# A change to a kernel

A Trainium2 kernel in Tile. Each change is traced through the code before it is run; then its result is given, and at the end why.

## The inputs

From the reference program:

~~~python
kernel_name = 'mk_macaron_d1_jaxref_r2_6da5e8'
~~~

The reference program's inputs, by name, type and shape:

~~~text
L0_attn_x: float32 [8, 1024, 512]
L0_attn_Wq: float32 [512, 512]
L0_attn_bq: float32 [512]
L0_attn_Wk: float32 [512, 512]
L0_attn_bk: float32 [512]
L0_attn_Wv: float32 [512, 512]
L0_attn_bv: float32 [512]
L0_attn_Wo: float32 [512, 512]
L0_attn_bo: float32 [512]
L0_ffn_w_router: float32 [512, 32]
L0_ffn_w_gate: float32 [32, 512, 512]
L0_ffn_w_up: float32 [32, 512, 512]
L0_ffn_w_down: float32 [32, 512, 512]
~~~

## The kernel

This version passes the check below. Parts that the changes do not touch are left out, as marked.

~~~python
import math
from contextlib import ExitStack
import numpy as np
import concourse.bass as bass
import concourse.tile as tile
from concourse import mybir
from concourse._compat import with_exitstack
from concourse.bass_types import dram_disjoint_views
from concourse.masks import make_identity, make_upper_triangular
F32 = mybir.dt.float32
I32 = mybir.dt.int32
BF16 = mybir.dt.bfloat16
AF = mybir.ActivationFunctionType
ALU = mybir.AluOpType
AX = mybir.AxisListType
PSUM = bass.MemoryType.PSUM
DRAM = bass.MemoryType.DRAM
P = 128
NHEAD = 16
HD = 32
EPS = 1e-5
CAPACITY_FACTOR = 1.25
G = 8
WAIT, PE, DVE = "wait", "pe", "dve"
def at_once(steps):
    while True:
        try:
            next(steps)
        except StopIteration as end:
            return end.value
class Block:
    def __init__(self, nc, tc, T, D, E, F):
        self.nc, self.tc = nc, tc
        self.T, self.D, self.E, self.F = T, D, E, F
        self.NT, self.KD, self.KF = T // P, D // P, F // P
        self.C = int(math.ceil(CAPACITY_FACTOR * T / E))
        self.NB = -(-self.C // P)
# ... lines 38 to 43 stand in the diff
        make_identity(nc, self.ident)
        self.before = pool.tile([P, P], F32, name="before")
        make_upper_triangular(nc, self.before, val=1.0, diag=False)
        self.ones = pool.tile([P, P], F32, name="ones")
        nc.vector.memset(self.ones, 1.0)
        self.rev = pool.tile([P, G, self.E], F32, name="rev")
        nc.gpsimd.iota(
            self.rev, pattern=[[0, G], [-1, self.E]], base=self.E, channel_multiplier=0,
            allow_small_or_imprecise_dtypes=True,
        )
        self.token = pool.tile([P, self.NT], F32, name="token")
# ... lines 55 to 58 left out
        self.w_router = pool.tile([P, self.KD, self.E], F32, name="w_router")
        nc.sync.dma_start(self.w_router, w_router.rearrange("(k p) e -> p k e", p=P))
        self.fold = pool.tile([P, self.E], F32, name="fold")
        nc.vector.tensor_copy(self.fold, self.ident[:, 0 : self.E])
        for k in range(1, P // self.E):
            nc.vector.tensor_tensor(
                self.fold, self.fold, self.ident[:, k * self.E : (k + 1) * self.E], ALU.add
# ... lines 66 to 68 left out
    def stats(self, pool, mv, x):
        st = pool.tile([P, 6], F32, tag="bnst", bufs=4, name="st")
        self.nc.vector.bn_stats(st, x)
        self.nc.vector.bn_aggr(mv, st)
    def normalizing(self, pool, mv):
        nc, G = self.nc, mv.shape[1]
        r, n, r2, n2 = (
            pool.tile([P, G], F32, tag=name, name=name) for name in ("rstd", "nmr", "r2", "n2")
        )
        nc.vector.tensor_scalar(r, mv[:, :, 1], EPS, None, ALU.add)
        nc.gpsimd.tensor_tensor(r, r, self.power[:, 0:G], ALU.pow)
        yield WAIT, 2
        nc.vector.scalar_tensor_tensor(n, mv[:, :, 0], -1.0, r, ALU.mult, ALU.mult)
        nc.vector.tensor_scalar(r2, r, 0.5, 1.0, ALU.mult, ALU.add)
        nc.vector.tensor_scalar(n2, n, 0.5, None, ALU.mult)
        return r, n, r2, n2
    def normalize(self, h, x, by, j):
        r, n, _, _ = by
# ... lines 87 to 92 stand in the diff
            out, x, r2[at, j : j + 1], n2[at, j : j + 1], ALU.mult, ALU.add
        )
    def transposed(self, psum, tag, out, x):
# ... lines 96 to 108 stand in the diff
        for k in range(KD):
            nc.tensor.matmul(
                pl[k * E : (k + 1) * E, :], self.w_router[:, k, :], xT[:, k, :],
# ... lines 112 to 118 stand in the diff
        for j in range(4):
# ... lines 120 to 126 stand in the diff
        rev = self.rev[:, 0:G, :]
        def wide(name):
            return pool.tile([P, G, E], F32, tag=name, bufs=1, name=name)
        def narrow(name, dtype=F32):
            return pool.tile([P, G], dtype, tag=name, bufs=2, name=name)
        def over_e(x):
            return x.unsqueeze(2).to_broadcast([P, G, E])
        token = self.token[:, t0 : t0 + G]
        ex, oh = wide("ex"), wide("oh")
        mx, se, m = narrow("mx"), narrow("se"), narrow("m")
        row = pool.tile([P, G, 2], F32, tag="row", name="row")
        yield DVE, 1.5
        nc.vector.tensor_reduce(mx, lg, AX.X, ALU.max)
        nc.vector.tensor_tensor(ex, lg, over_e(mx), ALU.subtract)
        nc.scalar.activation(ex, ex, AF.Exp)
        nc.vector.tensor_tensor(lg, lg, over_e(mx), ALU.is_equal)
        nc.vector.tensor_tensor(lg, lg, rev, ALU.mult)
        yield DVE, 1.6
        nc.vector.tensor_reduce(m, lg, AX.X, ALU.max)
        nc.vector.tensor_tensor(oh, rev, over_e(m), ALU.is_equal)
        run = pool.tile([P, G + 1, E], F32, tag="run", bufs=2, name="run")
        nc.vector.tensor_copy(run[:, 0, :], carry)
        for j in range(G):
            nc.vector.tensor_tensor(run[:, j + 1, :], run[:, j, :], oh[:, j, :], ALU.add)
        yield WAIT, 1
        yield PE, 1.2
        pp = psum.tile([P, G, E], F32, tag=tag, name="pp")
        nc.tensor.matmul(
            pp.rearrange("p g e -> p (g e)"), self.before,
            oh.rearrange("p g e -> p (g e)"), start=True, stop=False,
        )
        nc.tensor.matmul(
            pp.rearrange("p g e -> p (g e)"), self.ones,
            run[:, 0:G, :].rearrange("p g e -> p (g e)"), start=False, stop=True,
        )
        nc.vector.tensor_tensor(lg, pp, oh, ALU.mult)
        yield DVE, 1.2
        nc.vector.tensor_reduce(se, ex, AX.X, ALU.add)
        nc.vector.reciprocal(se, se)
        nc.vector.tensor_scalar(row[:, :, 1], se, 0.5, None, ALU.mult)
        nc.vector.tensor_copy(row[:, :, 0], token)
        pos, ok, s, u = narrow("pos"), narrow("ok"), narrow("s"), narrow("u")
        slot = narrow("slot", I32)
        nc.vector.tensor_reduce(pos, lg, AX.X, ALU.add)
        yield DVE, 2.0
        nc.vector.scalar_tensor_tensor(s, m, float(-P), pos, ALU.mult, ALU.add)
        for i in range(1, self.NB):
            nc.vector.tensor_scalar(
                u, pos, float(i * P), float((E - 1) * P), ALU.is_ge, ALU.mult
            )
            nc.vector.tensor_tensor(s, s, u, ALU.add)
        nc.vector.tensor_scalar(ok, pos, float(C), None, ALU.is_lt)
        nc.vector.tensor_scalar(s, s, float(E * P - self.NS), None, ALU.add)
        nc.vector.tensor_tensor(s, s, token, ALU.subtract)
# ... lines 181 to 191 left out
    def experts(self, table, src, dst, w_gate, w_up, w_down):
        nc, tc, C, KD, KF, D, E, T = self.nc, self.tc, self.C, self.KD, self.KF, self.D, self.E, self.T
        NB, n, half = self.NB, self.last, self.D // 2
        parts = [(i, min(P, C - i)) for i in range(0, C, P)]
        wide = dram_disjoint_views(dst, E * NB)
        with (
            tc.tile_pool(name="et", bufs=1) as tp,
            tc.tile_pool(name="ew", bufs=2) as wp,
            tc.tile_pool(name="ea", bufs=2) as ap,
            tc.tile_pool(name="eps", bufs=2, space=PSUM) as ps,
        ):
            R = NB * E
            rows = tp.tile([R, P, 2], F32, name="slots")
            nc.sync.dma_start(rows, table[0 : self.NS, :].rearrange("(r s) c -> r s c", s=P))
            nc.vector.tensor_copy(rows[R - E : R, n:P, :], rows[R - E : R, 0:n, :])
            at = [tp.tile([P, R], F32, name=f"at{i}") for i in range(2)]
            for i in range(2):
                pt = ps.tile([P, R], F32, tag="tp", name="pt")
# ... lines 210 to 220 left out
            for e in range(E):
# ... lines 222 to 227 left out
                mv = ap.tile([P, NB, 2], F32, tag="mv", name="mv")
# ... lines 229 to 236 left out
                by = at_once(self.normalizing(ap, mv))
# ... lines 238 to 242 left out
                rest = ap.tile([P, half], F32, tag="rest", name="rest")
# ... lines 244 to 249 left out
                for k in range(KD):
                    tp_ = ps.tile([P, C], F32, tag="tp", name="tp")
                    for i, (a, m) in enumerate(parts):
                        nc.tensor.transpose(
                            tp_[:, a : a + m], b[:m, i, k * P : (k + 1) * P],
                            self.ident[:m, :m],
# ... lines 256 to 258 left out
                for f in range(KF):
                    gp = ps.tile([P, C], F32, tag="gp", name="gp")
                    up = ps.tile([P, C], F32, tag="up", name="up")
                    for acc, w in ((gp, wg), (up, wu)):
                        for k in range(KD):
                            nc.tensor.matmul(
                                acc, w[:, k, f * P : (f + 1) * P], bT[:, k, :],
                                start=(k == 0), stop=(k == KD - 1),
# ... lines 267 to 269 left out
                    nc.vector.tensor_tensor(a[:, f, :], sg, up, ALU.mult)
                for i in range(NB):
                    yp = ps.tile([P, D], F32, tag="yp", name="yp")
                    ys = ap.tile([P, D], F32, tag="ys", bufs=3, name="ys")
                    gate = gates[:, i * E + e : i * E + e + 1]
                    index = go[:, i * E + e : i * E + e + 1]
                    to = wide[e * NB + i]
                    if i < NB - 1:
# ... lines 278 to 282 left out
                        nc.vector.scalar_tensor_tensor(
                            ys, yp, gate, x[:, i, :], ALU.mult, ALU.add
                        )
                    else:
                        for f in range(KF):
                            for c in range(2):
                                nc.tensor.matmul(
                                    yp[c * n : (c + 1) * n, 0:half], a[:, f, i * P : C],
                                    wd[:, f, c * half : (c + 1) * half],
                                    start=(f == 0), stop=(f == KF - 1),
                                )
                        ys = ys[:, 0:half]
                        nc.vector.scalar_tensor_tensor(
                            ys, yp[:, 0:half], gate, rest, ALU.mult, ALU.add
                        )
                        to = to.rearrange("t (c d) -> (t c) d", c=2)
                    nc.gpsimd.indirect_dma_start(
                        out=to, out_offset=bass.IndirectOffsetOnAxis(ap=index, axis=0),
                        in_=ys, in_offset=None, bounds_check=to.shape[0] - 1, oob_is_err=False,
                    )
class Attention:
    SLOTS = 16
    def __init__(self, s, L, B, x1, x2, out, table, inverse, zero, weights, biases, cos, sin):
        self.s, self.nc, self.tc = s, s.nc, s.tc
        self.L, self.B, self.LT, self.KD = L, B, L // P, s.KD
        self.x1, self.x2, self.out, self.table, self.carry = x1, x2, out, table, zero
# ... lines 309 to 320 stand in the diff
        self.advance(entry)
    def queue(self, entry):
        self.tasks.insert(sum(other[3] <= entry[3] for other in self.tasks), entry)
    def product(self):
        if entry := self.ready(PE):
            self.tasks.remove(entry)
            self.queue(entry)
            self.advance(entry)
    def advance(self, entry):
        try:
            kind, n = next(entry[0])
        except StopIteration:
            self.tasks.remove(entry)
            return
        entry[1:3] = (kind, self.now + n) if kind == WAIT else (kind, n)
    def ready(self, kind):
        for entry in self.tasks:
# ... lines 338 to 345 stand in the diff
                    self.advance(entry)
                elif entry[1] == DVE and self.credit >= entry[2]:
                    self.credit -= entry[2]
                    self.advance(entry)
                else:
                    break
    def finish(self):
        while self.tasks:
            self.now += 1
            self.step(100)
            while self.ready(PE):
                self.product()
    def group(self):
        try:
# ... lines 360 to 392 stand in the diff
        with (
            tc.tile_pool(name="bw", bufs=1) as wp,
            tc.tile_pool(name="b", bufs=2) as pool,
            tc.tile_pool(name="bps", bufs=1, space=PSUM) as psum,
        ):
# ... lines 398 to 403 stand in the diff
                self.load_qk(0, 0)
                for f in self.project(0, 0):
                    at_once(f())
                    self.now += 1
                    self.step(100)
                self.finish()
# ... lines 410 to 462 stand in the diff
        nc, s, KD, L = self.nc, self.s, self.KD, self.L
        D = s.D
        bq, bk, bv, bo = self.biases
        self.cs = wp.tile([P, L], F32, name="cs")
        self.sn = wp.tile([P, L], F32, name="sn")
        nc.sync.dma_start(self.cs, self.cos)
        nc.sync.dma_start(self.sn, self.sin)
        self.bias = wp.tile([P, 3, KD], F32, name="bias")
        for i, a in enumerate((bq, bk, bv)):
            nc.sync.dma_start(self.bias[:, i, :], a)
        self.scale = 1.0 / math.sqrt(HD)
        nc.vector.tensor_scalar(
            self.bias[:, 0, :], self.bias[:, 0, :], self.scale, None, ALU.mult
        )
        self.ident16 = wp.tile([P, P], BF16, name="ident16")
        nc.vector.tensor_copy(self.ident16, s.ident)
        self.ones16 = wp.tile([P, P], BF16, name="ones16")
        nc.vector.memset(self.ones16, 1.0)
# ... lines 481 to 489 stand in the diff
            nc.vector.tensor_copy(wide, self.bias[:, 2, k : k + 1].to_broadcast([P, P]))
            nc.tensor.matmul(
                pb, wide, self.w_vo[:, k, :], start=(k == 0), stop=(k == KD - 1)
            )
        nc.vector.tensor_tensor(bo_, bo_, pb, ALU.add)
        self.bo16 = wp.tile([P, D], BF16, name="bo16")
        nc.vector.memset(self.bo16, 0.0)
        piece = self.pool.tile([P, D], BF16, tag="piece", bufs=1, name="piece")
        for i in range(3):
            nc.vector.tensor_copy(piece, bo_)
# ... lines 500 to 512 stand in the diff
        xs = []
        for j in range(4):
            t = b * self.LT + half * 4 + j
            x = pool.tile([P, D], F32, tag="xt", bufs=4, name="xt")
            nc.sync.dma_start(x, self.x1[t * P : (t + 1) * P, :])
            xs.append(x)
        yield WAIT, 1
        since = self.now
        mv = pool.tile([P, 4, 2], F32, tag="mv", name="mv")
        for j, x in enumerate(xs):
            yield DVE, 0.9
# ... lines 524 to 542 stand in the diff
        for which in range(2):
            self.nc.sync.dma_start(
                w[:, which, :, :],
                self.weights[which][:, c * P : (c + 1) * P].rearrange("(k p) e -> p k e", p=P),
            )
        self.w_qk[b, c] = w
    def project(self, b, c):
        nc, pool, KD = self.nc, self.pool, self.KD
        if b == self.B:
# ... lines 552 to 585 stand in the diff
            a, m, z = h * HD, h * HD + half, (h + 1) * HD
            nc.sync.dma_start(rot[a:m, :], raw[m:z, :])
            nc.sync.dma_start(rot[m:z, :], raw[a:m, :])
# ... lines 589 to 605 stand in the diff
                    if k == KD // 2:
                        yield
                    nc.tensor.matmul(
# ... lines 609 to 767 stand in the diff
                for c in range(KD):
# ... lines 769 to 781 stand in the diff
        yield DVE, 0.9
# ... lines 783 to 816 stand in the diff
    w_router, w_gate, w_up, w_down, cos, sin, out,
):
    nc = tc.nc
    B, L, D = x.shape
    E, _, F = w_gate.shape
    T = B * L
    s = Block(nc, tc, T, D, E, F)
    NT, NG = s.NT, s.NT // G
    dram = ctx.enter_context(tc.tile_pool(name="dram", bufs=1, space=DRAM))
    x1 = dram.tile([T, D], F32, name="x1")
    x2 = dram.tile([T, D], F32, name="x2")
    tables = [dram.tile([s.NS + T, 2], F32, name=f"table{i}") for i in range(2)]
    inverse = [dram.tile([P // HD, 512], F32, name=f"inverse{i}") for i in range(2)]
    const = ctx.enter_context(tc.tile_pool(name="const", bufs=1))
    s.constants(const, w_router)
    zero = const.tile([P, E], F32, name="zero")
    nc.vector.memset(zero, 0.0)
    xf = x.rearrange("b l d -> (b l) d")
    of = out.rearrange("b l d -> (b l) d")
    with (
        tc.tile_pool(name="a", bufs=3) as pool,
        tc.tile_pool(name="aps", bufs=6, space=PSUM) as psum,
    ):
        none = pool.tile([P, s.NS // P, 2], F32, tag="none", bufs=1, name="none")
        nc.vector.memset(none[:, :, 0], float(T))
        nc.vector.memset(none[:, :, 1], 0.0)
        for table in tables:
            nc.scalar.dma_start(
                table[0 : s.NS, :].rearrange("(p r) c -> p r c", p=P), none
            )
        views = dram_disjoint_views(tables[0], NT)
        carry = zero
        for g in range(NG):
            rows = slice(g * G * P, (g + 1) * G * P)
            xg = pool.tile([P, G, D], F32, tag="xg", name="xg")
            hg = pool.tile([P, G, D], F32, tag="hg", name="hg")
            mv = pool.tile([P, G, 2], F32, tag="mv", name="mv")
            nc.sync.dma_start(xg, xf[rows, :].rearrange("(j p) d -> p j d", p=P))
            for j in range(G):
                s.stats(pool, mv[:, j, :], xg[:, j, :])
            by = at_once(s.normalizing(pool, mv))
            for j in range(G):
                s.normalize(hg[:, j, :], xg[:, j, :], by, j)
                s.rest(xg[:, j, :], xg[:, j, :], by, j)
            nc.sync.dma_start(x1[rows, :].rearrange("(j p) d -> p j d", p=P), xg)
            lg = pool.tile([P, G, E], F32, tag="lg", name="lg")
            for j in range(0, G, 4):
                at_once(s.logits(
                    [hg[:, j + i, :] for i in range(4)], lg[:, j : j + 4, :], pool, psum, "ps"
                ))
            carry = at_once(s.route(g * G, lg, pool, psum, "ps", carry, views))
# ... lines 868 to 881 left out
def kernel(**inputs):
# ... lines 883 to 894 left out
    arrays, args = {}, {}
    for name, a in given.items():
        a = np.ascontiguousarray(a)
        arrays[f"in_{name}"] = a
        args[name] = nc.dram_tensor(
# ... lines 900 to 906 left out
~~~

## The check

Each version is built for the chip and then run in the instruction-level simulator with its race detector on. The run must end, and the outputs must be finite and agree with the reference within bounds. A version can fail by a data race, a semaphore race, a deadlock, NaN or inf, wrong values, a read of memory that it has not written, or a refusal by the build. The simulator fills memory that was never written with NaN and refuses most reads of bytes that still belong to an earlier tile. Tile gives a tile its slot at its first write; tiles of one tag take their slots in the order in which the code first writes them, while other ready work may be reordered; a deadlock over slots is found when the kernel is built. The race detector takes semaphore waits and drains, with what follows from them, as order. Queue order serves between TensorE's matmuls and transposes, except in the row-tile case below; on another engine it does not order a compute instruction's write after an earlier compute instruction's read, whatever the distance. It also counts as data races, when nothing orders them, two engines on one PSUM bank and 32-partition quadrant, reads included; two matmuls from different row tiles of one tiling mode into one bank and quadrant; and two Pool instructions in which different Q7 cores both read or both write the same 16 partitions, the cores being counted from each operand's start partition. A wait on an engine's compute instruction covers its earlier compute instructions. Most reads of SBUF or PSUM bytes last written under another tensor's name are refused, padding included.

## Change 1, to the kernel above

~~~diff
--- before.py
+++ after.py
@@ -38,6 +38,7 @@
         self.last = self.C - (self.NB - 1) * P
         assert E * self.NB <= P and self.last * 2 == P and D % 2 == 0
         self.NS = self.NB * E * P
+        self.copy = nc.scalar.copy
     def constants(self, pool, w_router):
         nc = self.nc
         self.ident = pool.tile([P, P], F32, name="ident")
@@ -87,6 +88,11 @@
         self.nc.scalar.activation(
             h, x, AF.Identity, bias=n[:, j : j + 1], scale=r[:, j : j + 1]
         )
+    def normalize_(self, h, x, by, j):
+        r, n, _, _ = by
+        self.nc.vector.tensor_scalar(
+            h, x, r[:, j : j + 1], n[:, j : j + 1], ALU.mult, ALU.add
+        )
     def rest(self, out, x, by, j, at=slice(0, P)):
         _, _, r2, n2 = by
         self.nc.vector.tensor_scalar(
@@ -96,13 +102,18 @@
         tp = psum.tile([P, self.KD, P], F32, tag=tag, name="tp")
         for k in range(self.KD):
             self.nc.tensor.transpose(tp[:, k, :], x[:, k * P : (k + 1) * P], self.ident)
-        self.nc.scalar.copy(out, tp)
+        self.copy(out, tp)
     def logits(self, hs, lg, pool, psum, tag, bufs=2):
         nc, E, KD = self.nc, self.E, self.KD
         xT = pool.tile([P, KD, 4 * P], F32, tag="xT", bufs=bufs, name="xT")
-        for j, h in enumerate(hs):
+        j = 0
+        for h in hs:
+            if isinstance(h, tuple):
+                yield h
+                continue
             yield PE, 0.6
             self.transposed(psum, tag, xT[:, :, j * P : (j + 1) * P], h)
+            j += 1
         yield WAIT, 1
         yield PE, 1.1
         pl = psum.tile([P, 4 * P], F32, tag=tag, name="pl")
@@ -112,7 +123,7 @@
                 start=True, stop=True,
             )
         parts = pool.tile([P, 4 * P], F32, tag="parts", bufs=1, name="parts")
-        nc.scalar.copy(parts, pl)
+        self.copy(parts, pl)
         yield WAIT, 1
         yield PE, 1.8
         lp = psum.tile([P, 4, E], F32, tag=tag, name="lp")
@@ -120,7 +131,7 @@
             nc.tensor.matmul(
                 lp[:, j, :], parts[:, j * P : (j + 1) * P], self.fold, start=True, stop=True
             )
-        nc.scalar.copy(lg, lp)
+        self.copy(lg, lp)
         yield WAIT, 1
     def route(self, t0, lg, pool, psum, tag, carry, table):
         nc, E, C, G = self.nc, self.E, self.C, lg.shape[1]
@@ -309,12 +320,12 @@
         self.inverse = inverse
         self.done = set()
         self.there = set()
-        self.using = False
+        self.routed = 0
         self.weights, self.biases, self.cos, self.sin = weights, biases, cos, sin
         self.tasks, self.behind, self.half, self.now = [], [], None, 0
         self.credit = 0.0
         self.hT, self.w_qk, self.qk, self.v, self.oT = ({} for _ in range(5))
-        self.mrow, self.xs, self.mv = ({} for _ in range(3))
+        self.mrow, self.over, self.mv, self.held = ({} for _ in range(4))
     def start(self, task, rank=2):
         entry = [task, None, 0, rank]
         self.queue(entry)
@@ -338,8 +349,8 @@
             if entry[1] == kind and (kind != WAIT or entry[2] <= self.now):
                 return entry
         return None
-    def step(self, share=1.8):
-        self.credit = min(self.credit + share, max(share, 2.7))
+    def step(self, share, most=2.4):
+        self.credit = min(self.credit + share, max(share, most))
         for entry in list(self.tasks):
             while entry in self.tasks:
                 if entry[1] == WAIT and entry[2] <= self.now:
@@ -360,33 +371,33 @@
             next(self.half)
         except StopIteration:
             self.half = None
-    def stage(self, tops, sums, fill, begin):
+    def stage(self, top, sum_, fill, begin, whole=False):
         for i in range(self.SLOTS):
             self.now += 1
-            if tops:
-                tops[i]()
+            prs = {}
+            self.phase(top, sum_, i, 0, prs)
             for rank, task in begin.get(i, ()):
                 self.start(task, rank)
-            self.step()
+            self.step(1.3)
             if self.half:
                 assert i not in fill
                 self.group()
             elif i in fill:
-                group, whole = fill[i]
-                self.half = group()
+                self.half = fill[i]()
                 self.group()
                 if whole:
                     self.group()
-            else:
+            self.phase(top, sum_, i, 2, prs)
+            self.last_sums()
+            if sum_:
+                self.behind.append((*sum_, i, prs))
+            if not self.half:
                 self.product()
-            behind, self.behind = self.behind, []
-            if sums:
-                sums[i]()
-            self.divides = False
-            for f in behind:
-                f()
-            if not self.half and not self.divides:
-                self.product()
+            self.step(0.9)
+    def last_sums(self):
+        for args in self.behind:
+            self.weighed(*args)
+        self.behind = []
     def run(self):
         nc, tc = self.nc, self.tc
         F, KD = mybir.EngineType, self.KD
@@ -398,6 +409,8 @@
             self.pool, self.psum = pool, psum
             self.constants(wp)
             with tc.manual_schedule(engines={F.PE, F.Activation, F.DVE, F.Pool}):
+                self.s.copy = nc.vector.tensor_copy
+                self.load(2)
                 for half in range(2):
                     self.start(self.prepare(0, half, 0))
                     self.finish()
@@ -410,53 +423,62 @@
                 units = [(b, c) for b in range(self.B) for c in range(KD)]
                 for i, (b, c) in enumerate(units):
                     self.stage(
-                        self.tops(b, c), self.sums(*units[i - 1]) if i else None,
-                        self.fill(b, c), self.begin(b, c),
+                        (b, c), units[i - 1] if i else None, self.fill(b, c), self.begin(b, c),
+                        whole=(i == 0),
                     )
                 b = self.B - 1
                 self.stage(
-                    None, self.sums(*units[-1]), {}, {1: [(2, self.finished(b - 1, 1))]}
+                    None, units[-1], dict(zip((9, 10, 11, 12), self.output(b, 0))),
+                    {14: [(2, self.finished(b, 0))]}, whole=True,
                 )
-                for f in self.behind:
-                    f()
+                self.last_sums()
+                for f in self.output(b, 1):
+                    at_once(f())
+                self.start(self.finished(b, 1))
                 self.finish()
-                self.load_o()
-                for half in range(2):
-                    for f in self.output(b, half):
-                        at_once(f())
-                    self.start(self.finished(b, half))
-                    self.finish()
+                self.s.copy = nc.scalar.copy
     def begin(self, b, c):
         tasks = {}
-        if c == 0:
-            tasks[2] = [(0, self.loaded(2))]
-            if b > 1:
-                tasks[1] = [(2, self.finished(b - 2, 1))]
         if c == 1:
-            tasks[6] = [(0, self.loaded(3))]
+            if b > 0:
+                tasks[2] = [(0, self.loaded(3))]
             if b + 1 < self.B:
-                tasks[0] = [(1, self.prepare(b + 1, 0, 3))]
+                tasks[3] = [(1, self.prepare(b + 1, 0, 3))]
         if c == 2:
             if b + 1 < self.B:
-                tasks[6] = [(1, self.prepare(b + 1, 1, 4))]
+                tasks[2] = [(1, self.prepare(b + 1, 1, 4))]
             if b > 0:
-                tasks[5] = [(1, self.finished(b - 1, 0))]
+                tasks[3] = [(2, self.finished(b - 1, 0))]
+        if c == 3:
+            if 0 < b < self.B - 1:
+                tasks[2] = [(0, self.loaded(2))]
+            if b > 0:
+                tasks[3] = [(2, self.finished(b - 1, 1))]
         return tasks
     def fill(self, b, c):
         qk = self.project(*self.following(b, c))
-        o = [self.output(b - 1, half) for half in range(2)] if b > 0 else [[], []]
+        if b == c == 0:
+            self.v_groups = self.values(0)
+            v, self.v_groups = self.v_groups[:7], self.v_groups[7:]
+            return dict(enumerate(qk + v))
         if c == 0:
-            self.v_groups = self.values(b)
-        v = self.v_groups
-        groups, begins, whole = (
-            (qk + v[:5], (1, 2, 4, 6, 8, 9, 11, 13, 15), (1, 8)),
-            (v[5:] + qk + o[0][:2], (1, 2, 4, 6, 8, 9, 11, 13, 15), (1, 8)),
-            (o[0][2:] + qk, (1, 3, 5, 7, 9, 11) if o[0] else (5, 7, 9, 11), ()),
-            (o[1][:2] + qk + o[1][2:], None, ()),
-        )[c]
+            v, self.v_groups = self.v_groups[:4], self.v_groups[4:]
+            return dict(zip((0, 2, 4, 6, 8, 10, 12, 14), qk + v))
+        first, others = [], []
+        if c == 1:
+            first = self.v_groups
+            self.o_groups = [f for half in range(2) for f in self.output(b - 1, half)] if b else []
+        elif self.o_groups:
+            first, self.o_groups = self.o_groups[:1], self.o_groups[1:]
         if c == 3:
-            begins = ((1, 3) if o[1] else ()) + ((5, 7, 9, 11) if qk else ()) + (13, 15)
-        return {i: (group, i in whole) for i, group in zip(begins, groups)}
+            if b + 1 < self.B:
+                self.v_groups = self.values(b + 1)
+                others, self.v_groups = self.v_groups[:3], self.v_groups[3:]
+        else:
+            others, self.o_groups = self.o_groups[:3], self.o_groups[3:]
+        return (
+            dict(zip((0,), first)) | dict(zip((2, 4, 8, 12), qk)) | dict(zip((6, 10, 14), others))
+        )
     def following(self, b, c):
         return (b, c + 1) if c + 1 < self.KD else (b + 1, 0)
     def constants(self, wp):
@@ -481,9 +503,10 @@
         self.pieces = [wp.tile([P, 4, 4, HD], BF16, name=f"pieces{i}") for i in range(2)]
         for t in self.pieces:
             nc.vector.memset(t, 0.0)
-        bo_ = self.pool.tile([P, D], F32, tag="o", bufs=1, name="bo")
+        self.junk = wp.tile([P, 512], F32, name="junk")
+        bo_ = self.pool.tile([P, D], F32, tag="oT", bufs=9, name="bo")
         nc.sync.dma_start(bo_, bo.partition_broadcast(P))
-        self.load_o()
+        self.load(3)
         pb = self.psum.tile([P, D], F32, tag="m", name="pb")
         for k in range(KD):
             wide = self.pool.tile([P, P], F32, tag="wide", name="wide")
@@ -500,13 +523,13 @@
             p = slice(i * 32, i * 32 + 1)
             nc.vector.tensor_copy(self.bo16[p, :], piece[p, :])
             nc.vector.tensor_tensor(bo_, bo_, piece, ALU.subtract)
-    def load(self, a):
+    def load(self, which):
         self.w_vo = self.pool.tile([P, self.KD, self.s.D], F32, tag="wvo", bufs=1, name="wvo")
-        self.nc.sync.dma_start(self.w_vo, a.rearrange("(k p) e -> p k e", p=P))
-    def load_o(self):
-        self.load(self.weights[3])
+        self.nc.sync.dma_start(
+            self.w_vo, self.weights[which].rearrange("(k p) e -> p k e", p=P)
+        )
     def loaded(self, which):
-        self.load(self.weights[which])
+        self.load(which)
         yield from ()
     def prepare(self, b, half, later):
         nc, s, pool, D = self.nc, self.s, self.pool, self.s.D
@@ -524,19 +547,13 @@
             s.stats(pool, mv[:, j, :], x)
         yield DVE, 0.2
         by = yield from s.normalizing(pool, mv)
-        def row(j):
-            h = pool.tile([P, D], F32, tag="h", name="h")
-            s.normalize(h, xs[j], by, j)
-            return h
-        yield WAIT, 1
-        h = row(0)
         yield WAIT, max(1, later + since - self.now)
         self.hT[b, half] = hT = pool.tile([P, self.KD, 4 * P], F32, tag="hT", bufs=3, name="hT")
-        for j in range(4):
-            ahead = row(j + 1) if j < 3 else None
+        for j, x in enumerate(xs):
+            yield DVE, 0.5
+            s.normalize_(x, x, by, j)
             yield PE, 0.6
-            s.transposed(self.psum, "m", hT[:, :, j * P : (j + 1) * P], h)
-            h = ahead
+            s.transposed(self.psum, "m", hT[:, :, j * P : (j + 1) * P], x)
         self.there.add((b, half))
     def load_qk(self, b, c):
         w = self.pool.tile([P, 2, self.KD, P], F32, tag="wqk", name="wqk")
@@ -552,34 +569,33 @@
             return []
         self.load_qk(*self.following(b, c))
         w = self.w_qk[b, c]
-        self.qk[b, c] = dst = []
+        self.qk[b, c] = dst = {}
         work = []
-        for n in range(2):
-            for which in range(2):
-                def group(n=n, which=which):
-                    assert (b, n) in self.there, (b, n, self.now)
-                    if n == 0:
-                        name = "qk"[which]
-                        dst.append(pool.tile([P, self.L], F32, tag=name, bufs=3, name=name))
-                    acc = self.psum.tile([P, 512], F32, tag="m", name="pq")
-                    for k in range(KD):
-                        if k == KD // 2:
-                            yield
-                        nc.tensor.matmul(
-                            acc, w[:, which, k, :], self.hT[b, n][:, k, :],
-                            start=(k == 0), stop=(k == KD - 1),
-                        )
-                    self.start(self.rotated(dst[which], which, c, n, acc), rank=0)
-                work.append(group)
+        for which, n in ((0, 0), (1, 0), (1, 1), (0, 1)):
+            def group(n=n, which=which):
+                assert (b, n) in self.there, (b, c, n)
+                if n == 0:
+                    name = "qk"[which]
+                    dst[which] = pool.tile([P, self.L], F32, tag=name, bufs=3, name=name)
+                acc = self.psum.tile([P, 512], F32, tag="m", name="pq")
+                for k in range(KD):
+                    if k == KD // 2:
+                        yield
+                    nc.tensor.matmul(
+                        acc, w[:, which, k, :], self.hT[b, n][:, k, :],
+                        start=(k == 0), stop=(k == KD - 1),
+                    )
+                self.start(self.rotated(dst[which], b, c, which, n, acc), rank=0)
+            work.append(group)
         return work
-    def rotated(self, dst, which, c, n, acc):
+    def rotated(self, dst, b, c, which, n, acc):
         nc, pool = self.nc, self.pool
         cols = slice(n * 512, (n + 1) * 512)
         raw = pool.tile([P, 512], F32, tag="raw", name="raw")
         rot = pool.tile([P, 512], F32, tag="rot", name="rot")
-        nc.scalar.activation(
-            raw, acc, AF.Identity, bias=self.bias[:, which, c : c + 1],
-            scale=self.scale if which == 0 else 1.0,
+        nc.vector.tensor_scalar(
+            raw, acc, self.scale if which == 0 else 1.0, self.bias[:, which, c : c + 1],
+            ALU.mult, ALU.add,
         )
         half = HD // 2
         for h in range(P // HD):
@@ -589,17 +605,17 @@
         yield WAIT, 1
         nc.gpsimd.tensor_tensor(raw, raw, self.cs[:, cols], ALU.mult)
         yield WAIT, 1
-        yield DVE, 1.4
+        yield DVE, 1.3
         nc.vector.tensor_tensor(rot, rot, self.sn[:, cols], ALU.mult)
         nc.vector.tensor_tensor(dst[:, cols], raw, rot, ALU.add)
-        self.done.add((c, which, n))
+        self.done.add((b, c, which, n))
     def values(self, b):
         nc, KD, D, LT = self.nc, self.KD, self.s.D, self.LT
         self.v[b] = {}
         work = []
         for t in range(LT):
             def group(t=t):
-                self.v[b][t] = v = self.pool.tile([P, D], F32, tag="v", bufs=12, name="v")
+                v = self.pool.tile([P, D], F32, tag="v", bufs=12, name="v")
                 acc = self.psum.tile([P, D], F32, tag="m", name="pv")
                 hT, at = self.hT[b, t // 4], t % 4 * P
                 for k in range(KD):
@@ -609,159 +625,129 @@
                         acc, hT[:, k, at : at + P], self.w_vo[:, k, :],
                         start=(k == 0), stop=(k == KD - 1),
                     )
-                nc.scalar.copy(v, acc)
+                nc.vector.tensor_copy(v, acc)
+                self.v[b][t] = v
             work.append(group)
         return work
-    def scores(self, left, right, before=None):
-        nc = self.nc
-        scs = []
-        for pair in (0, 2):
-            sc = self.psum.tile([P, 2, 512], F32, tag="s", bufs=3, name="sc")
-            if before:
-                for i in range(2):
-                    before(sc[:, i, :], pair + i)
-            for i in range(2):
-                at = slice((pair + i) * HD, (pair + i + 1) * HD)
+    def phase(self, top, sum_, i, pair, prs):
+        nc, pool, psum = self.nc, self.pool, self.psum
+        other = 2 - pair
+        heads = [slice(h * HD, (h + 1) * HD) for h in range(4)]
+        if sum_:
+            q, k = self.qk[sum_][0], self.qk[sum_][1]
+            n, t = divmod(i, self.LT)
+            row = self.mrow[(*sum_, n)]
+            sb = psum.tile([P, 2, 512], F32, tag="sb", name="sb")
+            for h in range(2):
+                at = (other + h) * HD
                 nc.tensor.matmul(
-                    sc[:, i, :], left[at, :], right[at, :], start=not before, stop=True
+                    sb[:, h, :], self.ones16[at : at + 3, :], row[at : at + 3, :],
+                    start=True, stop=False,
                 )
-            scs.append((pair, sc))
-        return scs
-    def tops(self, b, c):
-        nc = self.nc
-        q, k = self.qk[b, c]
-        assert self.done == {(c, i, n) for i in range(2) for n in range(2)}, (b, c, self.done, self.tasks)
-        self.done.clear()
-        self.mrow[b, c] = {}
-        bursts = []
-        for g in range(2):
-            held = {}
-            for j in range(4):
-                for n in range(2):
-                    def burst(g=g, j=j, n=n, held=held):
-                        if j == n == 0:
-                            held["nm"] = self.pool.tile([P, 2, 4, 4], F32, tag="nm", name="nm")
-                        t = g * 4 + j
-                        scs = self.scores(
-                            q[:, t * P : (t + 1) * P], k[:, n * 512 : (n + 1) * 512]
-                        )
-                        for pair, sc in scs:
-                            nc.vector.tensor_reduce(
-                                held["nm"][:, n, j, pair : pair + 2], sc, AX.X, ALU.max,
-                                negate=True,
-                            )
-                        if j == 3 and n == 1:
-                            self.start(self.rows_of(b, c, g, held["nm"]), rank=0)
-                    bursts.append(burst)
-        return bursts
-    def rows_of(self, b, c, g, nm):
+        if top:
+            qa, ka = self.qk[top][0], self.qk[top][1]
+            g, rest = divmod(i, 8)
+            m, j = divmod(rest, 4)
+            assert {(*top, 0, g), (*top, 1, m)} <= self.done, (top, i, self.done, self.tasks)
+            if rest == pair == 0:
+                self.held = {
+                    name: pool.tile([P, 2, 4, 4], F32, tag=name, name=name)
+                    for name in ("nm", "se")
+                }
+            nm, se = (self.held[name] for name in ("nm", "se"))
+            sa = psum.tile([P, 2, 512], F32, tag="sa", bufs=2, name="sa")
+            for h in range(2):
+                at = heads[pair + h]
+                nc.tensor.matmul(
+                    sa[:, h, :], qa[at, (g * 4 + j) * P : (g * 4 + j + 1) * P],
+                    ka[at, m * 512 : (m + 1) * 512], start=True, stop=True,
+                )
+        if sum_:
+            for h in range(2):
+                at = heads[other + h]
+                nc.tensor.matmul(
+                    sb[:, h, :], k[at, t * P : (t + 1) * P], q[at, n * 512 : (n + 1) * 512],
+                    start=False, stop=True,
+                )
+            prs[other] = pr = pool.tile([P, 2, 512], F32, tag="pr", bufs=4, name="pr")
+            nc.scalar.activation(pr, sb, AF.Exp)
+        if top:
+            nc.vector.tensor_reduce(
+                nm[:, m, j, pair : pair + 2], sa, AX.X, ALU.max, negate=True
+            )
+            for h in range(pair, pair + 2):
+                nc.scalar.activation(
+                    self.junk, sa[:, h - pair, :], AF.Exp, bias=nm[:, m, j, h : h + 1],
+                    accum_out=se[:, m, j, h : h + 1],
+                )
+            if rest == 7 and pair == 2:
+                self.start(self.rows_of(*top, g, nm, se), rank=0)
+    def rows_of(self, b, c, g, nm, se):
         nc, pool = self.nc, self.pool
-        yield DVE, 1.2
+        yield WAIT, 1
+        yield DVE, 0.4
         m = pool.tile([P, 4, 4], F32, tag="top", name="top")
+        away = pool.tile([P, 2, 4, 4], F32, tag="away", name="away")
+        nc.vector.tensor_tensor(m, nm[:, 0, :, :], nm[:, 1, :, :], ALU.min)
+        for n in range(2):
+            nc.vector.tensor_tensor(away[:, n, :, :], m, nm[:, n, :, :], ALU.subtract)
+        nc.scalar.activation(away, away, AF.Exp)
+        yield WAIT, 1
+        yield DVE, 1.6
+        nc.vector.tensor_tensor(se, se, away, ALU.mult)
+        over = pool.tile([P, 4, 4], F32, tag="sum", name="sum")
+        nc.vector.tensor_tensor(over, se[:, 0, :, :], se[:, 1, :, :], ALU.add)
+        nc.vector.reciprocal(over, over)
         p = self.pieces[g]
-        nc.vector.tensor_tensor(m, nm[:, 0, :, :], nm[:, 1, :, :], ALU.min)
         for i in range(3):
             nc.vector.tensor_copy(p[:, :, :, i], m)
             if i < 2:
                 nc.vector.tensor_tensor(m, m, p[:, :, :, i], ALU.subtract)
         yield WAIT, 1
-        yield PE, 0.6
-        tp = self.psum.tile([P, 4, P], BF16, tag="m", name="tp16")
+        yield PE, 0.7
+        bank = self.psum.tile([P, 512], F32, tag="m", name="tp16")
+        tp = bank[:, 0:256].bitcast(BF16).rearrange("p (t q) -> p t q", t=4)
         for t in range(4):
             nc.tensor.transpose(
                 tp[:, t, :], p[:, t, :, :].rearrange("p h d -> p (h d)"), self.ident16
             )
-        self.mrow[b, c][g] = row = pool.tile([P, 512], BF16, tag="mrow", bufs=4, name="mrow")
-        nc.scalar.copy(row, tp.rearrange("p t q -> p (t q)"))
-    def sums(self, b, c):
-        nc, pool, LT = self.nc, self.pool, self.LT
-        q, k = self.qk[b, c]
-        bursts = []
-        self.oT[b, c] = {}
-        for n in range(2):
-            held = {}
-            for t in range(LT):
-                def burst(t=t, n=n, held=held):
-                    row = self.mrow[b, c][n]
-                    def shift(sc, h):
-                        at = h * HD
-                        nc.tensor.matmul(
-                            sc, self.ones16[at : at + 3, :], row[at : at + 3, :],
-                            start=True, stop=False,
-                        )
-                    scs = self.scores(
-                        k[:, t * P : (t + 1) * P], q[:, n * 512 : (n + 1) * 512], shift
-                    )
-                    prs = []
-                    for pair, sc in scs:
-                        pr = pool.tile([P, 2, 512], F32, tag="pr", bufs=6, name="pr")
-                        nc.scalar.activation(pr, sc, AF.Exp)
-                        prs.append(pr)
-                    self.behind.append(lambda: self.weighed(b, c, n, t, prs, held))
-                bursts.append(burst)
-        return bursts
-    def weighed(self, b, c, n, t, prs, held):
+        nc.tensor.transpose(
+            bank[0:16, 256:384], over.rearrange("p t h -> p (t h)"), self.s.ident
+        )
+        self.mrow[b, c, g] = row = pool.tile([P, 512], BF16, tag="mrow", bufs=4, name="mrow")
+        nc.vector.tensor_copy(row, tp.rearrange("p t q -> p (t q)"))
+        few = pool.tile([16, P], F32, tag="few", name="few")
+        nc.vector.tensor_copy(few, bank[0:16, 256:384])
+        kept = self.inverse[g]
+        nc.sync.dma_start(kept.rearrange("h (t q) -> t h q", q=P), few)
+        self.over[b, c, g] = d = pool.tile([P, 512], F32, tag="d", bufs=3, name="d")
+        for h in range(4):
+            nc.sync.dma_start(
+                d[h * HD : (h + 1) * HD, :], kept[h : h + 1, :].partition_broadcast(HD)
+            )
+    def weighed(self, b, c, i, prs):
         nc, LT = self.nc, self.LT
+        n, t = divmod(i, LT)
         if t == 0:
-            held["po"] = self.psum.tile([P, 512], F32, tag="po", name="po")
+            self.po = self.psum.tile([P, 512], F32, tag="po", name="po")
         for h in range(4):
             at = h * HD
             nc.tensor.matmul(
-                held["po"][at : at + HD, :], self.v[b][t][:, c * P + at : c * P + at + HD],
-                prs[h // 2][:, h % 2, :], start=(t == 0), stop=(t == LT - 1),
-            )
-        if t == 0:
-            held["acc"] = prs
-        elif t < LT - 1:
-            (a, b_), (p, q) = held["acc"], prs
-            nc.vector.tensor_tensor(a, a, p, ALU.add)
-            nc.vector.tensor_tensor(b_[:, 0, :], b_[:, 0, :], q[:, 0, :], ALU.add)
-            nc.gpsimd.tensor_tensor(b_[:, 1, :], b_[:, 1, :], q[:, 1, :], ALU.add)
-        else:
-            self.divides = True
-            self.start(self.divided(b, c, n, [held["acc"], prs], held["po"]))
-    def divided(self, b, c, n, parts, po):
-        nc, pool = self.nc, self.pool
-        den = self.psum.tile([P, 512], F32, tag="m", name="pd")
-        for i, prs in enumerate(parts):
-            for h in range(4):
-                at = h * HD
-                nc.tensor.matmul(
-                    den[at : at + HD, :], self.s.ones[:, 0:HD], prs[h // 2][:, h % 2, :],
-                    start=(i == 0), stop=(i == len(parts) - 1),
-                )
-        o = pool.tile([P, 512], F32, tag="o", bufs=1, name="o")
-        nc.scalar.copy(o, po)
-        d = pool.tile([P, 512], F32, tag="d", bufs=1, name="d")
-        nc.scalar.copy(d, den)
-        few = pool.tile([P, 16], F32, tag="few", bufs=1, name="few")
-        for h in range(4):
-            at = h * HD
-            nc.sync.dma_start(few[at : at + HD, :], d[at : at + 1, :])
-        yield WAIT, 2
-        yield DVE, 0.3
-        nc.vector.reciprocal(few, few)
-        nc.sync.dma_start(self.inverse[n].rearrange("h (p f) -> (h p) f", f=16), few)
-        for h in range(4):
-            at = h * HD
-            nc.sync.dma_start(
-                d[at : at + HD, :], self.inverse[n][h : h + 1, :].partition_broadcast(HD)
-            )
-        yield WAIT, 2
-        self.oT[b, c][n] = oT = pool.tile([P, 512], F32, tag="oT", bufs=9, name="oT")
-        nc.gpsimd.tensor_tensor(oT, o, d, ALU.mult)
+                self.po[at : at + HD, :], self.v[b][t][:, c * P + at : c * P + at + HD],
+                prs[h // 2 * 2][:, h % 2, :], start=(t == 0), stop=(t == LT - 1),
+            )
+        if t == LT - 1:
+            self.oT[b, c, n] = oT = self.pool.tile([P, 512], F32, tag="oT", bufs=9, name="oT")
+            nc.vector.tensor_tensor(oT, self.po, self.over[b, c, n], ALU.mult)
     def output(self, b, half):
         nc, pool, KD, D = self.nc, self.pool, self.KD, self.s.D
         work = []
         for j in range(4):
             def group(j=j):
                 if j == 0:
-                    assert not self.using
-                    self.using = True
                     self.mv[b, half] = pool.tile([P, 4, 2], F32, tag="mv3", name="mv3")
-                    self.xs[b, half] = []
                 t = b * self.LT + half * 4 + j
-                x = pool.tile([P, D], F32, tag="xr", bufs=4, name="xr")
+                x = pool.tile([P, D], F32, tag="xr", name="xr")
                 nc.sync.dma_start(x, self.x1[t * P : (t + 1) * P, :])
                 acc = self.psum.tile([P, D], F32, tag="m", name="px")
                 nc.tensor.matmul(acc, self.ones16, self.bo16, start=True, stop=False)
@@ -769,13 +755,12 @@
                     if c == KD // 2:
                         yield
                     nc.tensor.matmul(
-                        acc, self.oT[b, c][half][:, j * P : (j + 1) * P], self.w_vo[:, c, :],
+                        acc, self.oT[b, c, half][:, j * P : (j + 1) * P], self.w_vo[:, c, :],
                         start=False, stop=(c == KD - 1),
                     )
                 nc.vector.tensor_tensor(x, x, acc, ALU.add)
                 nc.sync.dma_start(self.x2[t * P : (t + 1) * P, :], x)
                 self.start(self.measured(self.mv[b, half][:, j, :], x), rank=1)
-                self.xs[b, half].append(x)
             work.append(group)
         return work
     def measured(self, mv, x):
@@ -783,34 +768,35 @@
         self.s.stats(self.pool, mv, x)
     def finished(self, b, half):
         nc, s, pool, D = self.nc, self.s, self.pool, self.s.D
-        xs = self.xs[b, half]
         yield DVE, 0.2
         by = yield from s.normalizing(pool, self.mv[b, half])
-        t0 = b * self.LT + half * 4
-        def row(j):
-            h = pool.tile([P, D], F32, tag="h3", name="h3")
-            s.normalize(h, xs[j], by, j)
-            self.start(left(j))
-            return h
+        first = b * self.LT + half * 4
+        def fetch(j):
+            x = pool.tile([P, D], F32, tag="h3", bufs=3, name="h3")
+            nc.sync.dma_start(x, self.x2[(first + j) * P : (first + j + 1) * P, :])
+            return x
+        xs = [fetch(0)]
+        yield WAIT, 2
+        def rows():
+            for j in range(4):
+                if j < 3:
+                    xs.append(fetch(j + 1))
+                yield from left(j)
+                yield xs[j]
         def left(j):
+            yield DVE, 1.0
+            rest = pool.tile([P, D], F32, tag="rs", name="rs")
+            s.rest(rest, xs[j], by, j)
+            nc.sync.dma_start(self.out[(first + j) * P : (first + j + 1) * P, :], rest)
+            s.normalize_(xs[j], xs[j], by, j)
+        lg = pool.tile([P, 4, s.E], F32, tag="lg", name="lg")
+        yield from s.logits(rows(), lg, pool, self.psum, "m", bufs=1)
+        while self.routed < b * 2 + half:
             yield WAIT, 1
-            yield DVE, 0.4
-            s.rest(xs[j], xs[j], by, j)
-            t = t0 + j
-            nc.sync.dma_start(self.out[t * P : (t + 1) * P, :], xs[j])
-            self.using = j < 3
-        def rows():
-            h = row(0)
-            for j in range(4):
-                ahead = row(j + 1) if j < 3 else None
-                yield h
-                h = ahead
-        yield WAIT, 1
-        lg = pool.tile([P, 4, s.E], F32, tag="lg", bufs=1, name="lg")
-        yield from s.logits(rows(), lg, pool, self.psum, "m", bufs=1)
         self.carry = yield from s.route(
-            t0, lg, pool, self.psum, "m", self.carry, self.table
-        )
+            first, lg, pool, self.psum, "m", self.carry, self.table
+        )
+        self.routed += 1
 @with_exitstack
 def tile_macaron(
     ctx: ExitStack, tc: tile.TileContext, x, wqT, wkT, wvT, woT, bq, bk, bv, bo,
~~~

### Trace

1. Hunks in order.
- `self.copy` is ScalarE by default and VectorE inside the manual schedule; it serves `transposed` and `logits`. `normalize_` is new, on VectorE.
- `logits` passes yielded tuples through.
- `stage` runs two `phase` calls per slot; `weighed` runs one slot behind.
- `run`, `begin`, `fill`: `load(2)` comes first, and weight loads and groups move to new slots.
- `constants`: new `junk`; `bo_` moves to tag `oT`.
- `prepare` normalizes in place. `project` changes order; `rotated` and `values` evacuate on VectorE.
- `phase`: PSUM tags `sb` (1 buf) and `sa` (2 bufs) replace `s` (3 bufs); Exp with `accum_out`.
- `rows_of`: a mixed-dtype `bank`, `few`, DRAM `inverse[g]`, `d`. `divided` is removed.
- `output`: `xr` falls to 2 bufs. `finished` reloads from `x2`.

2. Space. PSUM: `sa` 2×2 banks, `sb` 2, `m` 1, `po` 1, total 8. The old count was 6+1+1 = 8. `pb` of shape [P, D] in one bank, and slices of KD = 4, give D = 512; the input shape gives L = 1024, LT = 8. SBUF per partition, in KiB: `pr` −8, `h` −4, `o` −2, `xr` −4, `junk` +2, `d` +4, `h3` +2, `rs` +4, small tiles about +2. The net is a decrease.

3. Values. `nm` holds −max per key half, and `m = min` is −global max M. `away = exp(m − nm_n) = exp(max_n − M)`, so `se*away` summed over n is the denominator. `over` is [query, (t h)]; its transpose gives row t·4+h. `kept` viewed as "t h q" matches the 16 rows of `few`. `d` broadcasts row h over 32 partitions with columns (t q), the layout of `po`. `weighed` reads `prs[h // 2 * 2]`, and `prs[other]` holds heads other and other+1. `rotated` computes acc·scale + bias as before.

4. Row tiles in `phase`. `sa[:, h, :]` and `sb[:, h, :]` are separate banks. Phase 0 writes `sb` from row tiles 2 and 3, and phase 2 writes the same slot from row tiles 0 and 1. The new tile waits for `activation(pr, sb, AF.Exp)`, which waited on those matmuls, so a semaphore chain orders them. The shift matmul and the score matmul into one bank both start at partition `(other + h) * HD`, one row tile.

5. Two engines on `sa`: `tensor_reduce` (VectorE) reads both banks, and the Exp on ScalarE takes `nm` from that reduce as bias, so it waits for it. `junk` is only written, by ScalarE, and Tile tracks write-after-write on it.

6. The `wvo` slot (1 buf), trace order. Stage (0,0) holds `qk + v` at slots 0–10, whole, using Wv. The eighth v group runs at (0,1) slot 0. At (0,3) v[1] groups 0–2 run, at (1,0) groups 3–6 (the last begins at slot 14 and ends at 15), at (1,1) slot 0 group 7, ending at slot 1. `loaded(3)` comes at slot 2. Output groups run at (1,1) 6, 10, 14; (1,2) 0, 6, 10, 14; (1,3) 0, ending at slot 1. `loaded(2)` comes at slot 2, before v groups at slot 6. For b = B−1 no reload happens, so Wo stays for the tail. Each group reads the right weight.

7. `oT` slots (9). oT[b−1,0..3] are all written by (b,1) slot 0, eight tiles. oT[b,0,0] at (b,1) slot 8 is the ninth. oT[b,0,1] at (b,2) slot 0 is the tenth. Half 0 of b−1 is last read by output group j = 3, which begins in (b,2) slot 0 and finishes in slot 1. Question: does the tenth tile wait on a later instruction?
- In slot 0 the order is: group first half (bias, c = 0, 1), `phase` 2, then `last_sums` with `tensor_tensor(oT, self.po, ...)`.
- The first half of j = 3 reads oT[b−1,0,0] and oT[b−1,1,0] for the last time, before `last_sums` in trace order. These two free slots, so the tenth has room.
- The eleventh, (b,2) slot 8, follows the release of all of half 0. The count closes.

8. `v` slots (12). v[b] is read until `weighed(b,3,15)`, at (b+1,1) slot 0. v[b+1] groups 0–2 in (b,3) make 11 live tiles. In (b+1,0) the fill is `qk + v` on slots 0–14, so v groups 3–6 begin at slots 8, 10, 12, 14, with the copy one slot later.
- Group 3, copied at slot 9, is tile 12.
- Group 4, copied at slot 11, is tile 13. v[b][0] is last read by `weighed(b,3,8)`, traced at slot 9, so it is free.
- Group 5 at slot 13 and group 6 at slot 15 follow the release of v[b][1..] at slots 10 onward. No cycle.

9. `hT` (3). hT[b] is last read by `project(b,3)` in (b,2) slots 2, 4, 8, 12; the order (0,0), (1,0), (1,1), (0,1) frees hT[b,0] after slot 5. hT[b+1,0] is third. hT[b+1,1] is created at slot 3+4 = 7 or later, after that release. The `done` asserts: (0,1) projected at slot 12 is needed only at slot 8 of the next stage; (1,1) from slot 8 is needed at slot 4.

10. `mrow`/`over` timing. g = 1 starts at slot 15 and is needed at slot 8 of the next stage. `d[g=0]` lives from slot ~10 to slot 8 of the next stage, and `d[g=1]` from slot ~2 to slot 0 of the one after; at most 2 coexist. `inverse[g]` is a DRAM pool tile, so its write and reads are tracked.

11. The single `m` bank with half groups. While a group is open, `product()` is skipped by `if not self.half`, and PE steps advance only there. `step` advances WAIT and DVE entries only. A task allocates `m` only after a `yield PE`, and evacuates before its next yield. `rotated` starts within the group and reads `acc` at once, in `start`. `logits` yields PE after each tuple, so this holds.

12. `bank` in `rows_of`. bf16 transposes fill bytes 0–1023 and an fp32 transpose fills columns 256–383 of partitions 0–15, all under one tile name. Both readers are on VectorE and read only written bytes. The Trainium skill's "PSUM — Partial Sum Buffer" page states that a first matmul clears bits, not data, so the bf16 rows survive. Whether the builder accepts a bitcast output is not decided by the printed lines.

13. `finished`. For (b−1,0) it starts at (b,2) slot 3, after j = 3 wrote `x2` at slot 1 and its rank-1 `measured` (0.9 credit) ran. For (b−1,1) it starts at (b,3) slot 3, after slot 1. In the tail oT[b,3,0] is written at slot 8, outputs run at 9–12, and `finished` at 14. After the last `output(b, 1)`, `measured` tasks of rank 1 precede `finished` of rank 2. `rest` reads `xs[j]` before `normalize_` overwrites it in place, tracked by Tile. `h3` holds xs[j] and xs[j+1] within 3 bufs, but two `finished` tasks can overlap in the tail: half 0 still queued needs 2 and half 1 needs 2. Trace: half 0 starts at slot 14, waits until 16, and so has only xs[0]. In `finish`, `step(100)` advances both: half 0 fetches xs[1], half 1 holds xs[0]', three tiles. Half 1 then also passes its WAIT 2 a round later. By then `while self.ready(PE)` has transposed half 0's xs[0]; the next `left` yields DVE. Next round: half 0 already fetched xs[2] on resuming (xs[1], xs[2], xs[0]' live), and half 1 fetches xs[1]', a fourth. That DMA waits for half 0's xs[1], released by a transpose traced just after, and `left` on VectorE needs only xs[0]'. The sync queue is not in the manual set, and no VectorE instruction ahead of that transpose reads what that DMA loads.

14. The same overlap on `xT` (bufs=1). Half 0 has written `xT` for j = 0. In that round both tasks reach PE: half 0 transposes j = 1, then half 1 transposes its j = 0, and `self.copy(out, tp)` writes a new `xT` tile. That needs the one slot, held until half 0's router matmuls, which need half 0's copies for j = 2, 3. These stand later in VectorE's fixed order, and need the `m` bank that half 1's `tp` still holds. The wait is cyclic. The lag of one round follows from now = S+14 and S+16 at the two starts, each with WAIT 2 twice; half 0's `normalizing` wait ends at S+16, outside any `step` until `start`/`finish`, so the two run at most a round or two apart, while half 0 needs four rounds.

15. Weighing. Steps 2–12 close, with the bitcast left open. Step 14 gives a slot cycle on `xT` and `m` in the tail; the `routed` guard comes only after `logits`. The forecast is a deadlock found at build.

Verdict before the run: it deadlocks (chance of passing: 10 in 100).

### Result

The version deadlocked.

~~~text
DeadlockException: Deadlock detected!
Tile wqk_12204 (needed by I-12205, InstDMACopy from kernel.py::561) is waiting for a slot of tag 'wqk' (without tag= or offset=, a tile's tag is its name) of pool 'b' (bufs=2); all of that tag's slots are held by wqk_10682, wqk_11452.
Tile xt_13869 (needed by I-13870, InstDMACopy from kernel.py::540) is waiting for a slot of tag 'xt' (without tag= or offset=, a tile's tag is its name) of pool 'b' (bufs=4); all of that tag's slots are held by xt_13121, xt_13123, xt_13125, xt_13127.
Tile wvo_13066 (needed by I-13067, InstDMACopy from kernel.py::528) is waiting for a slot of tag 'wvo' (without tag= or offset=, a tile's tag is its name) of pool 'b' (bufs=1); all of that tag's slots are held by wvo_11569.
Tile xr_13685 (needed by I-13686, InstDMACopy from kernel.py::751) is waiting for a slot of tag 'xr' (without tag= or offset=, a tile's tag is its name) of pool 'b' (bufs=2); all of that tag's slots are held by xr_13303, xr_13510.
Tile xT_11809 (needed by I-11841, InstTensorCopy from kernel.py::105) is waiting for a slot of tag 'xT' (without tag= or offset=, a tile's tag is its name) of pool 'b' (bufs=1); all of that tag's slots are held by xT_11054.
Tile h3_11842 (needed by I-11843, InstDMACopy from kernel.py::776) is waiting for a slot of tag 'h3' (without tag= or offset=, a tile's tag is its name) of pool 'b' (bufs=3); all of that tag's slots are held by h3_11551, h3_11752, h3_11810.
Tile pq_11869 (needed by I-11870, InstMatmult from kernel.py::584) is waiting for a slot of tag 'm' of pool 'bps' (bufs=1); all of that tag's slots are held by tp_11836.
If the tiles on a line above must be live at the same time, raise bufs= for their tag or give some of them another tag.
  line 889, in kernel: with tile.TileContext(nc) as tc:
~~~

## Trying a fix

Step 14 names the xT/m cycle but places it in the tail. The pending wqk, xt and wvo tiles show it earlier, likely between finished(0, 0) from (1,2) slot 3 and finished(0, 1) from (1,3) slot 3. xT_11809 needs the slot of xT_11054, whose half still owes router matmuls; its own unevacuated tp_11836 holds m, so pq_11869 waits. The routed guard, put after logits, admits the second half too early. One half must leave logits before the next takes normalizing, h3 or xT tiles; waiting for its route too would waste slots. The same kind of slip stands in the tail: four at_once output groups write xr (2 bufs) before any measured task reads it, so the third waits on a later VectorE bn_stats.

~~~diff
--- before.py
+++ after.py
@@ -322,4 +322,5 @@
         self.there = set()
         self.routed = 0
+        self.scored = 0
         self.weights, self.biases, self.cos, self.sin = weights, biases, cos, sin
         self.tasks, self.behind, self.half, self.now = [], [], None, 0
@@ -435,4 +436,6 @@
                 for f in self.output(b, 1):
                     at_once(f())
+                    self.now += 1
+                    self.step(100)
                 self.start(self.finished(b, 1))
                 self.finish()
@@ -769,4 +772,6 @@
     def finished(self, b, half):
         nc, s, pool, D = self.nc, self.s, self.pool, self.s.D
+        while self.scored < b * 2 + half:
+            yield WAIT, 1
         yield DVE, 0.2
         by = yield from s.normalizing(pool, self.mv[b, half])
@@ -792,4 +797,5 @@
         lg = pool.tile([P, 4, s.E], F32, tag="lg", name="lg")
         yield from s.logits(rows(), lg, pool, self.psum, "m", bufs=1)
+        self.scored += 1
         while self.routed < b * 2 + half:
             yield WAIT, 1
~~~

With `scored`, every reader of one half's xT is traced before the next half's first copy, and only one half holds h3 and normalizing tiles. The tail step traces each bn_stats before the xr slot is wanted again. No space is added. The risk is a growing backlog: odd slots give 8 PE turns a stage, 32 a batch against about 30 needed, while mv3 has two slots. Other faults of this large change, such as the bitcast bank, may still surface. Chance of passing: 66 in 100.

The patched version deadlocked.

~~~text
DeadlockException: Deadlock detected!
Tile wqk_29061 (needed by I-29062, InstDMACopy from kernel.py::564) is waiting for a slot of tag 'wqk' (without tag= or offset=, a tile's tag is its name) of pool 'b' (bufs=2); all of that tag's slots are held by wqk_27534, wqk_28310.
Tile xr_29085 (needed by I-29086, InstDMACopy from kernel.py::754) is waiting for a slot of tag 'xr' (without tag= or offset=, a tile's tag is its name) of pool 'b' (bufs=2); all of that tag's slots are held by xr_28831, xr_28999.
Tile se_28605 (needed by I-28731, InstTensorReduce from kernel.py::175) is waiting for a slot of tag 'se' (without tag= or offset=, a tile's tag is its name) of pool 'b' (bufs=2); all of that tag's slots are held by se_28317, se_28692.
[cut]
~~~

### A second try, on top of the first

The first fault is gone, xT and h3 no longer wait, and one that it hid shows. The message is cut, but se_28605 explains it: it is route's tile narrow("se"), first written by I-28731, the tensor_reduce of ex. Its slots are held by se_28317 and se_28692, which fit the two [P, 2, 4, 4] tiles that phase makes for g = 0 and g = 1. The change's tag=name for "se" made both users share two slots of pool b. The g = 0 tile is last read by rows_of's tensor_tensor(se, se, away), a slot or so after g = 1 starts; the route reduce stands before it in VectorE's fixed order, so neither moves. Waiting wqk and xr tiles likely follow. Phase needs a tag of its own; no other name in phase or rows_of meets a printed one of route.

~~~diff
--- before.py
+++ after.py
@@ -655,5 +655,5 @@
             if rest == pair == 0:
                 self.held = {
-                    name: pool.tile([P, 2, 4, 4], F32, tag=name, name=name)
+                    name: pool.tile([P, 2, 4, 4], F32, tag=f"{name}_top", name=f"{name}_top")
                     for name in ("nm", "se")
                 }
~~~

With its own tag, phase keeps two se tiles: g is consumed by rows_of a few slots into g + 1, before the next one starts, and route's se no longer competes. The cost is at most 256 bytes a partition. The tile numbers place this failure late, about the last batch, so earlier batches seem to close; the tail, the bitcast bank and the numerical result remain untested risks. Chance of passing: 77 in 100.

The patched version passed the check.

The pass confirms that the shared `se` tag was the remaining fault; nothing ran on a chip. Together the patches cure the cycles, giving up only the overlap of one half's fetch and normalizing with the previous half's `logits`. The tail `step` was not tested alone. Corrections: the last read of `se` is `over`'s `ALU.add`, not the multiply; "only one half holds" normalizing tiles overlooks `prepare`, which shares their tags. The batch numbers were inferred.

## Why change 1 failed

The rule comes from the message and the code: a slot frees only after its tile's last access, read or write, and the manual schedule fixes the order on PE, VectorE, ScalarE and Pool. On these engines a write that waits for a slot must not stand, in its engine's order, ahead of the reader that frees the slot or of anything which that reader waits for.

For `xT`, the guard `while self.routed < b * 2 + half` stands after `logits`, too late to protect the one slot. `finished(b-1,0)` starts at (b,2) slot 3 and `finished(b-1,1)` 16 slots later. The earlier kernel had the same `bufs=1`, but started the two halves 28 slots apart.

The second fault falls under a further rule: tiles of one tag in one pool share its slots, whichever task makes them and whatever their shapes. `phase` and `route` both used "se" in pool `b`. Before the change there was no `phase`, and no other printed task of pool `b` used that tag, so `route` had both slots to itself.

On a chip. The build stops while the instructions are being ordered, so no program exists and nothing reaches a chip.

The trace in hindsight. The first cycle was found at the wrong place: step 14 named `xT` with one slot against `m`, and step 15's "in the tail" is false for this message, since the cycle is mid-run. Step 13 gave the starts at slot 3 of (b,2) and of (b,3) but never counted half 0's PE steps between them.

Step 13, "waits until 16, and so has only xs[0]", is false: `fetch(0)` follows `normalizing`, so it has none. Step 14, "S+14 and S+16", is false: the starts are S+14 and S+15. Step 13, "a round later", and step 14, "The lag of one round", are false too: half 0 reaches its first PE step at S+18 and half 1 at S+20, when half 0 has already transposed j = 0 and j = 1.

The tail overlap likely also deadlocks (not run); the `scored` guard removes it from the patched version. The trace counted neither `xr` in the tail, likely a further cycle (not run alone), nor the tag "se" shared by `phase` and `route`, which the second run showed. The patched version leaves the bitcast `bank` unchanged, so its pass settles step 12's builder doubt.

To carry over. When a change moves task starts closer together in a hand-ordered schedule, count each task's steps in the steady-state stages as well as the tail. Check that the guard serializing two tasks stands before the first write of any one-slot tile that they share, and where a new tile's tag is already used in the same pool, count the live tiles of all its users against its slots, in the order of their first writes and last reads.
